# Relative attention, then six layers of windowed attention and gated feed-forward

A Trainium2 kernel in raw Bass, and a series of changes to it. Each change is traced through the code, then its result is given.

The kernel computes a relative-position attention into `total`, then runs six layers on `state`, and finally adds the two. Within a layer, attention is a software pipeline over 32 tiles of 128 tokens: each call of `slot` works on up to four tiles at different ages, with PE, ACT, DVE, GpSimd and sync each running its own `slot`. The feed-forward part walks four pairs of sequences; `feed_forward` calls a begin for pair 0 and then `step(old, new)`, so the normalisation of one pair overlaps the hidden layer of the pair before. In the layers all matrix products go through the eight banks of `PS`, which are reused many times in a slot or step. Within the layers counted semaphores order the engines, with thresholds computed from the layer, sequence, tile or pair number.

## The inputs

The reference program's inputs, by name, type and shape:

~~~text
L0_attn_x: float32 [8, 512, 128]
L0_attn_W_q: float32 [128, 128]
L0_attn_b_q: float32 [128]
L0_attn_W_k: float32 [128, 128]
L0_attn_b_k: float32 [128]
L0_attn_W_v: float32 [128, 128]
L0_attn_b_v: float32 [128]
L0_attn_W_o: float32 [128, 128]
L0_attn_b_o: float32 [128]
L0_attn_rel_k_table: float32 [5, 8]
L0_attn_rel_v_table: float32 [5, 8]
L0_ffn_Wqkv: float32 [6, 128, 3072]
L0_ffn_q_scale: float32 [6, 64]
L0_ffn_k_scale: float32 [6, 64]
L0_ffn_Wo: float32 [6, 1024, 128]
L0_ffn_ln_g: float32 [6, 128]
L0_ffn_ln_b: float32 [6, 128]
L0_ffn_W1: float32 [6, 128, 682]
L0_ffn_b1: float32 [6, 682]
L0_ffn_W2: float32 [6, 341, 128]
L0_ffn_b2: float32 [6, 128]
~~~

## The kernel

This version passes the check below. Parts that the changes do not touch are left out, as marked.

~~~python
from contextlib import ExitStack
import numpy as np
import concourse.bass as bass
from concourse import mybir
from concourse.alu_op_type import AluOpType as ALU
F32 = mybir.dt.float32
F32R = mybir.dt.float32r
BF16 = mybir.dt.bfloat16
I32 = mybir.dt.int32
ACT = mybir.ActivationFunctionType
X = mybir.AxisListType.X
P = 128
B, N, D = 8, 512, 128
TPS = N // P
H = 16
HA = D // H
HB = 64
INNER = H * HB
W = 32
NW = P // W
PAIRS = H // 2
LAYERS = 6
FF = int(D * 4 * 2 / 3)
FC = [(0, 128), (128, 128), (256, FF - 256)]
MASKED = -1.0e30
SCALE_A = float(np.float32(1.0) / np.sqrt(np.float32(HA)))
RSQRT_SEED = float(0x5F3759DF)
HB1 = HB + 1
C_ID = 0
C_ROPE = C_ID + P
C_MQ = C_ROPE + 4 * TPS * HB
C_MQ0 = C_MQ + 2 * W
C_FAR = C_MQ0 + 2 * W
C_NEAR = C_FAR + P + 1
C_PART = C_NEAR + H
NCONST = C_PART + 4
# ... lines 37 to 67 left out
def bc(ap, where, n):
    ap = ap.unsqueeze(where)
    return ap.broadcast_to([n if i == where else m for i, m in enumerate(ap.shape)])
def rsqrt_steps(dve, sem, count, y, x, half_x, tmp):
    def step(instruction):
        nonlocal count
        count = count + 1
        instruction.then_inc(sem, 1)
# ... lines 76 to 86 left out
RSQRT_OPS = 3 + 3 * 3
def norm_and_constants(nc, x, const, state, rank, eps):
    with ExitStack() as ctx:
        sb = lambda n, s, d=F32: ctx.enter_context(nc.sbuf_tensor(n, s, d))
        sem = lambda n: ctx.enter_context(nc.semaphore(n))
        NT = B * TPS
# ... lines 93 to 104 left out
        def _(sp):
            sp.dma_start(tiles, x.rearrange("s (t p) d -> p (s t) d", p=P)).then_inc(x_in, 16)
            sp.dma_start(rank["const"][:], const).then_inc(const_in, 16)
        @block.gpsimd
        def _(pool):
            pool.memset(rank["mean_w"][:], 1.0 / D).then_inc(const_made, 1)
            pool.wait_ge(const_in, 16)
            pool.tensor_copy(rank["id_bf"][:], rank["const"][:, C_ID:C_ID + P]).then_inc(const_made, 1)
            pool.tensor_copy(rank["mask_bf"][:], rank["const"][:, C_MQ:C_NEAR]).then_inc(const_made, 1)
            pool.wait_ge(const_made, 3)
# ... lines 115 to 132 left out
def relative_attention(nc, x, Wq, bq, Wk, bk, Wv, bv, Wo, bo, rel_k, rel_v, state, total, rank):
    with ExitStack() as ctx:
        sb = lambda n, s, d=F32: ctx.enter_context(nc.sbuf_tensor(n, s, d))
        sem = lambda n: ctx.enter_context(nc.semaphore(n))
        G = 4
        NG = H // G
# ... lines 139 to 172 left out
        S = ctx.enter_context(nc.psum_tensor("a_S", [P, 4, 512], F32))
        PT = ctx.enter_context(nc.psum_tensor("a_PT", [P, 2, 512], F32))
        O = ctx.enter_context(nc.psum_tensor("a_O", [P, NG, P], F32))
        M = ctx.enter_context(nc.psum_tensor("a_M", [P, 512], F32))
        SUMS, TURNED, Y = slice(0, 9 * H), slice(160, 160 + P), slice(288, 288 + D)
# ... lines 178 to 208 left out
        NPAIR = TPS * PAIRS
        def region(qt):
            return (0, P, 1) if qt == 0 else (P * qt - 1, P + 1, 0)
# ... lines 212 to 230 left out
            def load_xa(s):
                sp.dma_start(xa[:], state[:, bass.ds(s, 1), :, :].rearrange("p a t d -> p (a t) d")).then_inc(xa_in, 16)
            def load_xo(s):
                sp.dma_start(xo[:], x[bass.ds(s, 1), :, :].rearrange("a (t p) d -> p (a t) d", p=P)).then_inc(xo_in, 16)
# ... lines 235 to 241 left out
        PAR = 16 * (4 * (2 + 3 * G) + 3 + 1 + 4 + 2)
# ... lines 243 to 274 left out
            def near_products(s, qt):
                if qt >= 2:
                    pe.wait_ge(near_ready, 6 * (s * TPS + qt - 1))
                pe.matmul(S[:, 2 + qt % 2, 0:3 * D], xT[:, 1 + P * qt:1 + P * (qt + 1)], w_all[:], start=True, stop=True)
                pe.matmul(PT[:, qt % 2, 0:2 * D], xT[:, P * qt:P * (qt + 1)], w_all[:, D:3 * D],
                          start=True, stop=True).then_inc(near_mm, 1)
# ... lines 281 to 295 left out
            def turn_weights(s, n):
                qt = n // PAIRS
                for j in range(2):
                    pe.wait_ge(exped, 2 * (s * NPAIR + n) + j + 1)
                    if n:
                        pe.wait_ge((flip_dve, flip_act)[j], s * NPAIR + n)
                    for kt in range(qt + 1):
                        last = pe.transpose(PT[:, j, P * kt:P * (kt + 1)],
                                            probs[:, 2 * (n % 2) + j, P * kt:P * (kt + 1)], ident)
                    last.then_inc(flipped, 1)
# ... lines 306 to 319 left out
            def turn_sums(s, qt):
                u = s * TPS + qt
                pe.wait_ge(sums_out, u + 1)
                pe.wait_ge(seq_done, u + 1)
                keep = ident.rearrange("p (h c) -> p h c", h=G)[:, :, 0:HA + 1]
                for g in range(NG):
                    last = pe.matmul(M[:, 36 * g:36 * (g + 1)], sumsT[:, g, :], keep, start=True, stop=True,
                                     skip_group_check=True)
                last.then_inc(sums_turned, 1)
            def turn_output(s, qt):
                pe.wait_ge(fin, 4 * (s * TPS + qt) + 4)
                pe.transpose(M[:, TURNED], on[:], ident).then_inc(on_T, 1)
            def project_output(s, qt):
                pe.wait_ge(oT_ready, s * TPS + qt + 1)
                pe.matmul(M[:, Y], oT[:], wo[:], start=True, stop=True).then_inc(y_mm, 1)
# ... lines 335 to 385 left out
            def turn_output(s, qt):
                act.wait_ge(on_T, s * TPS + qt + 1)
                act.activation(oT[:], M[:, TURNED], ACT.Copy).then_inc(oT_ready, 1)
            def copy_sums(s, qt):
                act.wait_ge(summed, s * NPAIR + (qt + 1) * PAIRS)
                act.activation(sumsT[:], O[:], ACT.Copy).then_inc(sums_out, 1)
# ... lines 392 to 425 left out
        def _(dve):
# ... lines 427 to 450 left out
            def add_output(s, qt):
                dve.wait_ge(y_mm, s * TPS + qt + 1)
                if qt == 0:
                    dve.wait_ge(bias_made, 8 + 1 + s)
                dve.tensor_tensor(total[:, bass.ds(s, 1), qt, :], M[:, Y].unsqueeze(1),
                                  xo[:, qt, :].unsqueeze(1), ALU.add).then_inc(seq_done, 1)
            dve.memset(rden[:], 0.0).then_inc(seq_done, 1)
            with dve.Fori(0, B) as s:
# ... lines 459 to 487 left out
                for n in range(NPAIR):
# ... lines 489 to 500 left out
                    if at == PAIRS - 1:
                        dve.wait_ge(nm_ready, s * NPAIR + n + 1)
                        for i in range(2):
                            dve.scalar_tensor_tensor(d01[:, i, :], s01[:, i, qt, :], SCALE_A, nm[:, qt % 2, :],
                                                     ALU.mult, ALU.add).then_inc(d01_ready, 1)
                normalize(s, TPS - 1)
                add_output(s, TPS - 1)
            dve.wait_ge(seq_done, B * TPS + 1)
def windowed_layers(nc, Wqkv, qs, ks, Wout, ln_g, ln_b, W1, b1, W2, b2, state, total, rank, out):
    with ExitStack() as ctx:
        sb = lambda n, s, d=F32: ctx.enter_context(nc.sbuf_tensor(n, s, d))
        sem = lambda n: ctx.enter_context(nc.semaphore(n))
# ... lines 513 to 555 left out
        PS = ctx.enter_context(nc.psum_tensor("PS", [P, 8, 512], F32))
# ... lines 557 to 559 left out
        RN_OPS = RSQRT_OPS + 1
        FFW_IN = 16 * (1 + 3 * 3 + 2 + 1)
        VS_IN = 16 * 8
        def placed(par, w):
            return ((0, None, 1, 2), (0, 1, 2, None))[par][w]
        made = sem("made")
# ... lines 566 to 585 left out
        qT_made, kT_made = sem("qT_made"), sem("kT_made")
        v_made = sem("v_made")
        s_mm = sem("s_mm")
        m_made = sem("m_made")
        e_made = sem("e_made")
        pw_made = sem("pw_made")
        pt_mm, pT_made = sem("pt_mm"), sem("pT_made")
        xf_begun = sem("xf_begun")
        pv_begun = sem("pv_begun")
        pv_half = sem("pv_half")
        pv_mm = sem("pv_mm")
        rden_made, on_made = sem("rden_made"), sem("on_made")
        ot_mm = sem("ot_mm")
        oT_made = sem("oT_made")
        y_mm = sem("y_mm")
        attn_done = sem("attn_done")
        ft_mm, fsf_made, mean_mm, cen_made = sem("ft_mm"), sem("fsf_made"), sem("mean_mm"), sem("cen_made")
        sqf_made, var_mm, f_chain, rb_mm = sem("sqf_made"), sem("var_mm"), sem("f_chain"), sem("rb_mm")
        xn_made, fh_made, fl_made, b2_made = sem("xn_made"), sem("fh_made"), sem("fl_made"), sem("b2_made")
# ... lines 605 to 610 left out
        def attention(eng, lay, slot):
            for t in range(TPS):
                slot(lay, 0, t, range(t + 1))
            with eng.Fori(1, B) as s:
                for t in range(TPS):
                    slot(lay, s, t, range(4))
            for t in range(3):
                slot(lay, B, t, range(t + 1, 4))
        def number(lay, s, t):
            return lay * (B * TPS) + s * TPS + t
        def before(s, t, n=1):
            return (s, t - n) if t >= n else (s - 1, t - n + TPS)
        def feed_forward(eng, begin, step):
            begin(0)
            with eng.Fori(0, B // 2 - 1) as i:
                step(i, i + 1)
            step(B // 2 - 1, None)
        @block.sync
        def _(sp):
            def load_attention(lay):
                sp.dma_start(w_raw, Wqkv[bass.ds(lay, 1), :, :].rearrange("a c n -> (a c) n")).then_inc(raw_in, 16)
                sp.dma_start(w_out[:], Wout[bass.ds(lay, 1), :, :].rearrange("a (j p) d -> p (a j) d", p=P)).then_inc(wout_in, 16)
                for i, v in enumerate((qs, ks)):
                    v = v[bass.ds(lay, 1), :]
                    wide = v.broadcast_to([P, HB])
                    sp.dma_start(qk_scale[:, 2 * i, :], wide).then_inc(scale_in, 16)
                    sp.dma_start(qk_scale[:, 2 * i + 1, 0:32], wide[:, 32:64]).then_inc(scale_in, 16)
                    sp.dma_start(qk_scale[:, 2 * i + 1, 32:64], wide[:, 0:32]).then_inc(scale_in, 16)
            def load_ffn(lay):
                sp.dma_start(w1_raw[:], W1[bass.ds(lay, 1), :, :].rearrange("a c n -> (a c) n")).then_inc(ffw_in, 16)
                for j, (o, w) in enumerate(FC):
                    sp.dma_start(w2[0:w, j, :], W2[bass.ds(lay, 1), o:o + w, :].rearrange("a c n -> (a c) n")).then_inc(ffw_in, 16)
                    for i in range(2):
                        sp.dma_start(b1c[0:w, i, j:j + 1],
                                     b1[bass.ds(lay, 1), FF * i + o:FF * i + o + w].rearrange("a c -> c a"),
                                     allow_slow_non_contiguous=True).then_inc(ffw_in, 16)
                for i, v in enumerate((ln_g, ln_b)):
                    sp.dma_start(gbc[:, i:i + 1], v[bass.ds(lay, 1), :].rearrange("a c -> c a"),
                                 allow_slow_non_contiguous=True).then_inc(ffw_in, 16)
                sp.dma_start(b2r[:], b2[bass.ds(lay, 1), :].broadcast_to([P, D])).then_inc(ffw_in, 16)
            def layer(lay, prefetch):
                sp.wait_ge(ffn_done, lay * B + B)
                load_ffn(lay)
                def slot(lay, s, t, ages):
                    T = number(lay, s, t)
                    sm, tm = before(s, t)
                    if 0 in ages:
                        if t == 0:
                            sp.wait_ge(ffn_done, lay * B + s + 1)
                        sp.wait_ge(attn_done, T + 1)
                        src = state[:, bass.ds(s, 1), t, :].rearrange("p a d -> p (a d)")
                        sp.dma_start(xcur[:, t, :], src).then_inc(x_in[t], 16)
                    if 1 in ages:
                        sp.wait_ge(v_made, 2 * T)
                        sp.wait_ge(pv_mm, T)
                        now, last = tm % 2, 1 - tm % 2
                        for par in range(2):
                            r = 2 * W * par
                            for to, tile, at, n in [(r, last, P - W, W)] + [(r + W, now, 0, W)]:
                                sp.dma_start(vs[to:to + n, now, 0, :, :], va[at:at + n, tile, par, :, :]).then_inc(vs_in[now], 16)
                            for w in range(1, NW):
                                k = placed(par, w)
                                if k is not None:
                                    sp.dma_start(vs[r:r + 2 * W, now, k, :, :],
                                                 va[W * (w - 1):W * (w + 1), now, par, :, :]).then_inc(vs_in[now], 16)
                attention(sp, lay, slot)
                if prefetch:
                    sp.wait_ge(attn_done, lay * (B * TPS) + B * TPS + TPS)
                    load_attention(lay + 1)
                def source(i, a):
                    return state[:, bass.ds(i * 2 + a, 1), :, :].rearrange("p a t d -> p (a t) d")
                def load(i):
                    sp.sem_inc(xf_begun, 1)
                    for a in range(2):
                        sp.wait_ge(ft_mm, lay * B + i * 2 + a + 1)
                        sp.dma_start(xf[:, a, :, :], source(i, a)).then_inc(xf_in[a], 16)
                def step(old, new):
                    if new is not None:
                        load(new)
                    for a in range(2):
                        sp.wait_ge(ffn_done, lay * B + old * 2 + a + B - 1)
                        sp.dma_start(xr[:, a, :, :], source(old, a)).then_inc(xr_in[a], 16)
                sp.wait_ge(attn_done, lay * (B * TPS) + B * TPS + TPS)
                feed_forward(sp, load, step)
            sp.wait_ge(made, 5)
            load_attention(0)
            with sp.Fori(0, LAYERS - 1) as lay:
                layer(lay, True)
            layer(LAYERS - 1, False)
            for s in range(B):
                sp.wait_ge(totaled, s + 1)
                sp.dma_start(out[s].rearrange("(t p) d -> p t d", p=P), total[:, s, :, :]).then_inc(out_done, 16)
            sp.wait_ge(out_done, 16 * B)
        @block.gpsimd
        def _(pool):
            pool.memset(zeros[:], 0.0).then_inc(made, 1)
            pool.memset(va[:], 1.0).then_inc(made, 1)
            pool.memset(fsf[:, :, 0:1], 0.0).then_inc(made, 1)
            pool.memset(kT[:], 0.0).then_inc(made, 1)
            pool.memset(b1c[:], 0.0).then_inc(made, 1)
            def layer(lay):
                pool.wait_ge(scale_in, 96 * lay + 96)
                pool.wait_ge(attn_done, lay * (B * TPS) + TPS)
                for i in range(4):
                    pool.tensor_tensor(rope[:, i, :, :],
                                       rank["const"][:, C_ROPE + i * TPS * HB:C_ROPE + (i + 1) * TPS * HB].rearrange("p (t d) -> p t d", t=TPS),
                                       bc(qk_scale[:, i, :], 1, TPS), ALU.mult).then_inc(rope_made, 1)
                def slot(lay, s, t, ages):
                    T = number(lay, s, t)
                    if 0 not in ages:
                        return
                    mine = t1[:, t % 2, :, :]
                    for i in range(2):
                        pool.wait_ge(t_made, 4 * T + 2 * i + 2)
                        pool.tensor_tensor(mine[:, i, :], mine[:, i, :], t2[:, i, :], ALU.add).then_inc(added, 1)
                    pool.wait_ge(kT_made, 4 * T)
                    none = bc(zeros[:], 2, 2)
                    left = none if t == 0 else kT[:, 1 - t % 2, :, :, P:P + W]
                    pool.tensor_tensor(kT[:, t % 2, :, :, 0:W], left, none, ALU.add).then_inc(carried, 1)
                    pool.wait_ge(rn_chain, (T + 1) * RN_OPS)
                    for i, done in enumerate((qn_made, kn_made)):
                        pool.wait_ge(added, 2 * T + i + 1)
                        h = mine[:, i, :].rearrange("p (h d) -> p h d", h=H)
                        pool.tensor_tensor(h, h, bc(rn[:, H * i:H * (i + 1)], 2, HB), ALU.mult).then_inc(done, 1)
                attention(pool, lay, slot)
                def norm(i):
                    for a in range(2):
                        pool.wait_ge(cen_made, lay * B + i * 2 + a + 1)
                        pool.tensor_tensor(sqf[:, a, :], cen[:, a, :], cen[:, a, :], ALU.mult).then_inc(sqf_made, 1)
                def step(old, new):
                    if new is not None:
                        norm(new)
                    pool.wait_ge(ffw_in, FFW_IN * lay + FFW_IN)
                    for a in range(2):
                        pool.wait_ge(xr_in[a], 16 * (lay * (B // 2) + old) + 16)
                        pool.tensor_tensor(xr[:, a, :, :], xr[:, a, :, :], bc(b2r[:], 1, TPS), ALU.add).then_inc(b2_made, 1)
                feed_forward(pool, norm, step)
            with pool.Fori(0, LAYERS) as lay:
                layer(lay)
        @block.tensor
        def _(pe):
            def split_matmul(out, hi, lo, w_hi, w_lo):
                pe.matmul(out, hi, w_hi, start=True, stop=False)
                pe.matmul(out, lo, w_hi, start=False, stop=False)
                return pe.matmul(out, hi, w_lo, start=False, stop=True)
            def project(i, bank, t, done):
                for c in range(2):
                    cols = slice(INNER * i + 512 * c, INNER * i + 512 * (c + 1))
                    last = split_matmul(PS[:, bank + c, :], xh[:, t % 2, :], xl[:, t % 2, :], w_hi[:, cols], w_lo[:, cols])
                last.then_inc(done, 1)
            def turn_tile(i, bank, t, done):
                for j in range(PAIRS):
                    last = pe.transpose(PS[:, bank + j // 4, P * (j % 4):P * (j % 4 + 1)],
                                        t1[:, t % 2, i, P * j:P * (j + 1)], ident)
                last.then_inc(done, 1)
            def score_pairs(t, pairs):
                for pair in pairs:
                    for w in range(NW):
                        last = pe.matmul(PS[W * w:W * (w + 1), 6 + pair // 4, P * (pair % 4):P * (pair % 4 + 1)],
                                         qT[:, pair, W * w:W * (w + 1)],
                                         kT[:, t % 2, pair, :, W * w:W * (w + 2)],
                                         start=False, stop=True, skip_group_check=True)
                return last
            def slot(lay, s, t, ages):
                T = number(lay, s, t)
                (s1, tile1), (s2, tile2) = before(s, t, 1), before(s, t, 2)
                if 0 in ages:
                    if 3 not in ages:
                        pe.wait_ge(t_made, 4 * T)
                    pe.wait_ge(x_in[t], 16 * (lay * B + s) + 16)
                    pe.transpose(PS[:, 3, 0:P], xcur[:, t, :], ident).then_inc(xt_mm, 1)
# ... lines 782 to 791 left out
                if 1 in ages:
                    pe.wait_ge(v_made, 2 * T)
                    pe.wait_ge(attn_done, T + 2)
                    pe.wait_ge(qn_made, T)
                    turn_tile(0, 4, tile1, qt_mm)
# ... lines 797 to 800 left out
                if 0 in ages:
                    if 1 in ages:
                        pe.wait_ge(qT_made, 2 * T)
                    project(2, 4, t, v_mm)
                if 2 in ages:
                    if 0 in ages:
                        pe.wait_ge(t_made, 4 * T + 2)
                    for c in range(2):
                        pe.wait_ge(pw_made, 2 * (T - 2) + c + 1)
# ... lines 810 to 813 left out
                if 1 in ages:
                    pe.wait_ge(qT_made, 2 * T)
                    pe.wait_ge(kT_made, 4 * T)
                    pe.wait_ge(carried, T)
                    for par in range(2):
                        pe.matmul(PS[:, 6 + par, :], id_bf[:], bc(mask_q[tile1], 1, PAIRS),
                                  start=True, stop=False, skip_group_check=True)
                    score_pairs(tile1, range(0, 2))
                if 2 in ages:
                    pe.wait_ge(vs_in[tile2 % 2], VS_IN * (lay * (B * 2) + s2 * 2 + tile2 // 2) + VS_IN)
                    pe.wait_ge(pT_made, 2 * (T - 1))
                    pe.sem_inc(pv_begun, 1)
                    for c, done in enumerate((pv_half, pv_mm)):
                        if c == 1 and 0 in ages:
                            pe.wait_ge(t_made, 4 * T + 4)
                            pe.sem_inc(pv_begun, 1)
                        for pair in range(4 * c, 4 * (c + 1)):
                            for par in range(2):
                                rows = slice(2 * W * par, 2 * W * (par + 1))
                                for w in range(NW):
                                    k = placed(par, w)
                                    v = va[rows, tile2 % 2, par, pair, :] if k is None else vs[rows, tile2 % 2, k, pair, :]
                                    last = pe.matmul(PS[W * w:W * (w + 1), 2 * c + par, HB1 * (pair % 4):HB1 * (pair % 4 + 1)],
                                                     pT[rows, pair, W * w:W * (w + 1)], v, start=True, stop=True,
                                                     skip_group_check=True)
                        last.then_inc(done, 1)
                if 1 in ages:
                    score_pairs(tile1, range(2, 5))
                if 2 in ages:
                    if 0 in ages:
                        pe.wait_ge(v_made, 2 * T + 2)
                    pe.wait_ge(on_made, 2 * T)
                    for c in range(2):
                        for j in range(4):
                            last = pe.transpose(PS[:, 4 + c, P * j:P * (j + 1)],
                                                on[:, 4 * c + j, :, :].rearrange("p r d -> p (r d)"), ident)
                        last.then_inc(ot_mm, 1)
                if 1 in ages:
                    score_pairs(tile1, range(5, PAIRS)).then_inc(s_mm, 1)
            def feed(lay):
                def turn(i, a):
                    pe.wait_ge(xf_in[a], 16 * (lay * (B // 2) + i) + 16)
                    pe.wait_ge(ffn_done, lay * B + i * 2 + a + B - 3)
                    for t in range(TPS):
                        last = pe.transpose(PS[:, (0, 6)[a], P * t:P * (t + 1)], xf[:, a, t, :], ident)
                    last.then_inc(ft_mm, 1)
                def mean(i, a):
                    pe.wait_ge(fsf_made, 2 * (lay * B + i * 2 + a) + 2)
                    pe.matmul(PS[:, (1, 7)[a], :], mean_w[:], fsf[:, a, 0:N], start=True, stop=True).then_inc(mean_mm, 1)
                def variance(i, a):
                    pe.wait_ge(sqf_made, lay * B + i * 2 + a + 1)
                    for t in range(TPS):
                        last = pe.matmul(PS[:, 1, TPS * a + t:TPS * a + t + 1], sqf[:, a, P * t:P * (t + 1)], mean_w[:, 0:1],
                                         start=True, stop=True, skip_group_check=True)
                    last.then_inc(var_mm, 1)
                def spread(i, a):
                    pe.wait_ge(f_chain, (lay * (B // 2) + i + 1) * RN_OPS)
                    for t in range(TPS):
                        last = pe.matmul(PS[:, (1, 7)[a], P * t:P * (t + 1)], rstd[:, TPS * a + t:TPS * a + t + 1].broadcast_to([P, P]),
                                         ident, start=True, stop=True, skip_group_check=True)
                    last.then_inc(rb_mm, 1)
                def hidden(i, a, j):
                    U = lay * B + i * 2 + a
# ... lines 877 to 879 left out
                    for k, (sem_read, done) in enumerate(((gel_made, g_mm), (h_made, a_mm))):
                        bank = 2 + (6 * a + 2 * j + k) % 4
                        pe.wait_ge(sem_read, 3 * U + j)
                        cols = slice(FF * (1 - k) + o, FF * (1 - k) + o + w)
                        split_matmul(PS[0:w, bank, :], w1_hi[:, cols], w1_lo[:, cols], fh[:, a, :], fl[:, a, :]).then_inc(done, 1)
                def output(i, a):
                    pe.wait_ge(h_made, 3 * (lay * B + i * 2 + a) + 4)
                    for t in range(TPS):
                        for j, (o, w) in enumerate(FC):
                            last = pe.matmul(PS[:, (0, 6)[a], P * t:P * (t + 1)], hT[0:w, a, j, P * t:P * (t + 1)],
                                             w2[0:w, j, :], start=(j == 0), stop=(j == 2), skip_group_check=True)
                    last.then_inc(y2_mm, 1)
                def begin(new):
                    for stage in (turn, mean, variance, spread):
                        stage(new, 0)
                        stage(new, 1)
                def step(old, new):
                    def both(stage):
                        if new is not None:
                            stage(new, 0)
                            stage(new, 1)
                    both(turn)
                    hidden(old, 0, 0)
                    hidden(old, 0, 1)
                    pe.wait_ge(fl_made, lay * B + old * 2 + 2)
                    both(mean)
                    hidden(old, 0, 2)
                    hidden(old, 1, 0)
                    both(variance)
                    output(old, 0)
                    hidden(old, 1, 1)
                    hidden(old, 1, 2)
                    both(spread)
                    output(old, 1)
                pe.wait_ge(attn_done, lay * (B * TPS) + B * TPS + TPS)
                pe.wait_ge(hi1_made, lay + 1)
                pe.wait_ge(lo1_made, lay + 1)
# ... lines 917 to 919 left out
            with pe.Fori(0, LAYERS) as lay:
                pe.wait_ge(ffn_done, lay * B + B)
                pe.wait_ge(hi_made, 3 * lay + 3)
                pe.wait_ge(lo_made, 3 * lay + 3)
# ... lines 924 to 927 left out
        def _(act):
            copy = lambda o, i: act.activation(o, i, ACT.Copy)
            def slot(lay, s, t, ages):
                T = number(lay, s, t)
                p = t % 2
                if 0 in ages:
                    act.wait_ge(xt_mm, T + 1)
                    act.wait_ge(xl_made, T + 1)
                    act.wait_ge(xsf_made, 3 * T)
                    copy(xsf[0:64, p, 0:P], PS[0:64, 3, 0:P]).then_inc(xsf_made, 1)
                    copy(xsf[64:P, p, 1:P + 1], PS[64:P, 3, 0:P]).then_inc(xsf_made, 1)
                    copy(xsf[64:P, p, 0:1], zeros[64:P, 0, 0:1] if t == 0 else xsf[64:P, 1 - p, P:P + 1]).then_inc(xsf_made, 1)
                    act.wait_ge(ss_made, 2 * T)
                    act.wait_ge(q_mm, T + 1)
                    for c in range(2):
                        act.activation(sq[:, 0, 512 * c:512 * (c + 1)], PS[:, c, :], ACT.Square).then_inc(sq_made, 1)
                if 2 in ages:
                    act.wait_ge(pt_mm, 2 * (T - 2))
                    for c in range(2):
                        act.wait_ge(e_made, 2 * (T - 2) + c + 1)
                        act.activation(pw[:, 8 * c:8 * (c + 1), :], e[:, 8 * c:8 * (c + 1), :], ACT.Exp).then_inc(pw_made, 1)
                if 1 in ages:
                    act.wait_ge(qt_mm, T + 1)
                    for c in range(2):
                        copy(qT[:, 4 * c:4 * (c + 1), :], PS[:, 4 + c, :].rearrange("p (j q) -> p j q", j=4)).then_inc(qT_made, 1)
                if 0 in ages:
                    act.wait_ge(k_mm, T + 1)
                    for c in range(2):
                        act.activation(sq[:, 1, 512 * c:512 * (c + 1)], PS[:, 2 + c, :], ACT.Square).then_inc(sq_made, 1)
                if 1 in ages:
                    act.wait_ge(kt_mm, T + 1)
                    for c in range(2):
                        for par in range(2):
                            rows = slice(HB * par, HB * (par + 1))
                            copy(kT[rows, 1 - p, 4 * c:4 * (c + 1), par, W:],
                                 PS[rows, 6 + c, :].rearrange("p (j q) -> p j q", j=4)).then_inc(kT_made, 1)
                if 2 in ages:
                    act.wait_ge(pv_mm, T)
                    for c in range(2):
                        act.wait_ge(pt_mm, 2 * (T - 2) + c + 1)
                        copy(pT[:, 4 * c:4 * (c + 1), :], PS[:, c, :].rearrange("p (j q) -> p j q", j=4)).then_inc(pT_made, 1)
                if 0 in ages:
                    act.wait_ge(v_mm, T + 3)
                    act.wait_ge(pv_mm, T + 1)
                    if t:
                        act.wait_ge(vs_in[1 - p], VS_IN * (lay * (B * 2) + s * 2 + (t - 1) // 2) + VS_IN)
# ... lines 974 to 978 left out
                if 2 in ages:
                    for c in range(2):
                        act.wait_ge(ot_mm, 2 * T - 1 + c)
                        act.wait_ge(y_mm, T)
                        copy(oT[:, 4 * c:4 * (c + 1), :],
                             PS[:, 4 + c, :].rearrange("p (j q) -> p j q", j=4)).then_inc(oT_made, 1)
            def feed(lay):
                def shift(i):
                    for a in range(2):
                        act.wait_ge(ft_mm, lay * B + i * 2 + a + 3)
                        copy(fsf[0:64, a, 0:N], PS[0:64, (0, 6)[a], :]).then_inc(fsf_made, 1)
                        copy(fsf[64:P, a, 1:N + 1], PS[64:P, (0, 6)[a], :]).then_inc(fsf_made, 1)
                def step(old, new):
                    if new is not None:
                        shift(new)
                    for a in range(2):
                        for j, (o, w) in enumerate(FC):
                            C = (lay * B + old * 2 + a) * 3 + j
                            act.wait_ge(g_mm, C + 1)
                            act.wait_ge(h_made, C)
                            act.activation(gel[0:w, (3 * a + j) % 2, :], PS[0:w, 2 + (6 * a + 2 * j) % 4, :], ACT.Gelu,
                                           bias=b1c[0:w, 1, j:j + 1]).then_inc(gel_made, 1)
                feed_forward(act, shift, step)
            act.wait_ge(made, 5)
            copy(credit[:, 15:16], zeros[:, 0, 0:1]).then_inc(gel_made, 1)
            with act.Fori(0, LAYERS) as lay:
                act.wait_ge(raw_in, 16 * lay + 16)
                act.wait_ge(ffn_done, lay * B + B)
                for i in range(3):
                    copy(w_hi[:, INNER * i:INNER * (i + 1)], w_raw[:, INNER * i:INNER * (i + 1)]).then_inc(hi_made, 1)
                attention(act, lay, slot)
                act.wait_ge(ffw_in, FFW_IN * lay + FFW_IN)
                copy(w1_hi[:], w1_raw[:]).then_inc(hi1_made, 1)
                feed(lay)
        @block.vector
        def _(dve):
            def slot(lay, s, t, ages):
                T = number(lay, s, t)
# ... lines 1017 to 1024 left out
                if 2 in ages:
                    dve.wait_ge(s_mm, T - 1)
                    dve.tensor_reduce(m[:], PS[:, 6:8, :].rearrange("p b (h k) -> p (b h) k", h=8), X, ALU.max).then_inc(m_made, 1)
                    dve.wait_ge(m_made, T - 1)
                    dve.wait_ge(pw_made, 2 * (T - 2))
                    for c in range(2):
                        hs = slice(8 * c, 8 * (c + 1))
                        dve.tensor_tensor(e[:, hs, :], PS[:, 6 + c, :].rearrange("p (h k) -> p h k", h=8),
                                          bc(m[:, hs], 2, 2 * W), ALU.subtract).then_inc(e_made, 1)
                if 3 in ages:
                    dve.wait_ge(y_mm, T)
                    dve.tensor_tensor(state[:, bass.ds(s3, 1), tile3, :], PS[:, 4, 0:D].unsqueeze(1),
                                      xcur[:, tile3, :].unsqueeze(1), ALU.add).then_inc(attn_done, 1)
                if 0 in ages:
                    dve.wait_ge(kt_mm, T)
                    dve.wait_ge(added, 2 * T)
                    for i in range(2):
                        for c in range(2):
# ... lines 1043 to 1046 left out
                            o2 = t2[:, i, cols].rearrange("p (h d) -> p h d", h=8)
                            dve.tensor_tensor(o1, src, bc(rope[:, 2 * i, t, :], 1, 8), ALU.mult)
                            dve.tensor_tensor(o2[:, :, 0:32], src[:, :, 32:64], bc(rope[:, 2 * i + 1, t, 0:32], 1, 8), ALU.mult)
                            dve.tensor_tensor(o2[:, :, 32:64], src[:, :, 0:32], bc(rope[:, 2 * i + 1, t, 32:64], 1, 8),
                                              ALU.mult).then_inc(t_made, 1)
                    for i in range(2):
                        dve.tensor_reduce(ss[:, H * i:H * (i + 1)], sq[:, i, :].rearrange("p (h d) -> p h d", h=H),
                                          X, ALU.add).then_inc(ss_made, 1)
                if 2 in ages:
                    for c in range(2):
                        if c == 0:
                            dve.wait_ge(pv_half, T - 1)
                            dve.wait_ge(ot_mm, 2 * T - 2)
                        else:
                            dve.wait_ge(pv_mm, T + 1)
                        o = PS[:, 2 * c:2 * c + 2, 0:4 * HB1].rearrange("p r (j e) -> p r j e", e=HB1)
                        pairs = slice(4 * c, 4 * (c + 1))
                        dve.reciprocal(rden[:, :, pairs], o[:, :, :, HB]).then_inc(rden_made, 1)
                        dve.wait_ge(rden_made, 2 * (T - 2) + c + 1)
                        dve.tensor_tensor(on[:, pairs, :, :].rearrange("p j r d -> p r j d"), o[:, :, :, 0:HB],
                                          bc(rden[:, :, pairs], 3, HB), ALU.mult).then_inc(on_made, 1)
                if 0 in ages:
                    dve.wait_ge(ss_made, 2 * T + 2)
                    dve.wait_ge(kn_made, T)
                    dve.tensor_scalar(ss[:], ss[:], 1e-24, None, ALU.max).then_inc(rn_chain, 1)
                    dve.wait_ge(rn_chain, T * RN_OPS + 1)
                    rsqrt_steps(dve, rn_chain, T * RN_OPS + 1, rn[:], ss[:], half_ss[:], rn_tmp[:])
            def feed(lay):
                def center(i, a):
                    U = lay * B + i * 2 + a
                    dve.wait_ge(fsf_made, 2 * U + 2)
                    dve.wait_ge(mean_mm, U + 1)
                    dve.tensor_tensor(cen[:, a, :], fsf[:, a, 0:N], PS[:, (1, 7)[a], :], ALU.subtract).then_inc(cen_made, 1)
                def deviations(i):
                    V = lay * (B // 2) + i
                    dve.wait_ge(var_mm, lay * B + i * 2 + 2)
                    dve.tensor_scalar(var[:], PS[:, 1, 0:2 * TPS], 1e-5, None, ALU.add).then_inc(f_chain, 1)
                    dve.wait_ge(f_chain, V * RN_OPS + 1)
                    rsqrt_steps(dve, f_chain, V * RN_OPS + 1, rstd[:], var[:], half_v[:], f_tmp[:])
                def norm(i, a):
                    U = lay * B + i * 2 + a
                    dve.wait_ge(rb_mm, U + 1)
                    dve.wait_ge(ffw_in, FFW_IN * lay + FFW_IN)
                    dve.tensor_tensor(cen[:, a, :], cen[:, a, :], PS[:, (1, 7)[a], :], ALU.mult).then_inc(xn_made, 1)
                    dve.wait_ge(xn_made, 2 * U + 1)
                    dve.tensor_scalar(cen[:, a, :], cen[:, a, :], gbc[:, 0:1], gbc[:, 1:2], ALU.mult, ALU.add).then_inc(xn_made, 1)
                    dve.wait_ge(xn_made, 2 * U + 2)
                    dve.tensor_copy(fh[:, a, :], cen[:, a, :]).then_inc(fh_made, 1)
                    dve.wait_ge(fh_made, U + 1)
                    dve.tensor_tensor(fl[:, a, :], cen[:, a, :], fh[:, a, :].bitcast(F32), ALU.subtract).then_inc(fl_made, 1)
                def hidden(i, a, j):
                    U = lay * B + i * 2 + a
                    o, w = FC[j]
                    dve.wait_ge(a_mm, 3 * U + j + 1)
                    dve.wait_ge(gel_made, 3 * U + j + 2)
                    dve.scalar_tensor_tensor(hT[0:w, a, j, :], PS[0:w, 2 + (6 * a + 2 * j + 1) % 4, :],
                                             b1c[0:w, 0, j:j + 1], gel[0:w, (3 * a + j) % 2, :],
                                             ALU.add, ALU.mult).then_inc(h_made, 1)
                def finish(i, a):
                    U = lay * B + i * 2 + a
                    dve.wait_ge(y2_mm, U + 1)
                    dve.wait_ge(b2_made, U + 1)
                    dve.tensor_tensor(state[:, bass.ds(i * 2 + a, 1), :, :].rearrange("p a t d -> p (a t) d"),
                                      PS[:, (0, 6)[a], :].rearrange("p (t d) -> p t d", t=TPS),
                                      xr[:, a, :, :], ALU.add).then_inc(ffn_done, 1)
                def begin(new):
                    center(new, 0)
                    center(new, 1)
                    deviations(new)
                    norm(new, 0)
                    norm(new, 1)
                def step(old, new):
                    hidden(old, 0, 0)
                    hidden(old, 0, 1)
                    if new is not None:
                        center(new, 0)
                        center(new, 1)
                    hidden(old, 0, 2)
                    hidden(old, 1, 0)
                    if new is not None:
                        deviations(new)
                    finish(old, 0)
                    hidden(old, 1, 1)
                    hidden(old, 1, 2)
                    if new is not None:
                        norm(new, 0)
                        norm(new, 1)
                    finish(old, 1)
# ... lines 1135 to 1140 left out
            with dve.Fori(0, LAYERS) as lay:
# ... lines 1142 to 1149 left out
                feed(lay)
            dve.wait_ge(ffn_done, LAYERS * B + B)
            for s in range(B):
                dve.tensor_tensor(total[:, s, :, :], total[:, s, :, :], state[:, s, :, :], ALU.add).then_inc(totaled, 1)
def build(nc, x, Wq, bq, Wk, bk, Wv, bv, Wo, bo, rel_k, rel_v, Wqkv, qs, ks, Wout, ln_g, ln_b,
          W1, b1, W2, b2, const, out, only=None):
    with ExitStack() as ctx:
        sb = lambda n, s, d=F32: ctx.enter_context(nc.sbuf_tensor(n, s, d))
# ... lines 1158 to 1163 left out
        if only == "A":
            with nc.semaphore("z") as z, nc.Block() as block:
                @block.sync
                def _(sp):
                    sp.dma_start(out.rearrange("s (t p) d -> p (s t) d", p=P), total[:].rearrange("p s t d -> p (s t) d")).then_inc(z, 16)
                    sp.wait_ge(z, 16)
            return
        windowed_layers(nc, Wqkv, qs, ks, Wout, ln_g, ln_b, W1, b1, W2, b2, state, total, rank, out)
_INS = ["x", "W_q", "b_q", "W_k", "b_k", "W_v", "b_v", "W_o", "b_o", "rel_k_table", "rel_v_table"]
_INS = ["L0_attn_" + n for n in _INS] + ["L0_ffn_" + n for n in (
    "Wqkv", "q_scale", "k_scale", "Wo", "ln_g", "ln_b", "W1", "b1", "W2", "b2")]
def kernel(**inputs):
# ... lines 1176 to 1179 left out
    for name in _INS + ["const"]:
        a = constants() if name == "const" else np.ascontiguousarray(inputs[name])
        arrays["in_" + name] = a
        args.append(nc.dram_tensor("in_" + name, a.shape, mybir.dt.from_np(a.dtype), kind="ExternalInput").ap())
    args.append(nc.dram_tensor("out_0", (B, N, D), F32, kind="ExternalOutput").ap())
# ... lines 1185 to 1187 left out
~~~

## The check

Each version is built for the chip and then run in the instruction-level simulator with its race detector on. The run must end, and the outputs must be finite and agree with the reference within bounds. A version can fail by a data race (a PSUM bank conflict among them), a semaphore race, a deadlock, NaN or inf, wrong values, a read of memory that it has not written, or a refusal by the build. The simulator fills memory that was never written with NaN and refuses most reads of bytes that still belong to an earlier tile.

## Change 1, to the kernel above

~~~diff
--- before.py
+++ after.py
@@ -737,14 +737,11 @@
                     for a in range(2):
                         pool.wait_ge(cen_made, lay * B + i * 2 + a + 1)
                         pool.tensor_tensor(sqf[:, a, :], cen[:, a, :], cen[:, a, :], ALU.mult).then_inc(sqf_made, 1)
-                def step(old, new):
-                    if new is not None:
-                        norm(new)
                     pool.wait_ge(ffw_in, FFW_IN * lay + FFW_IN)
                     for a in range(2):
-                        pool.wait_ge(xr_in[a], 16 * (lay * (B // 2) + old) + 16)
+                        pool.wait_ge(xr_in[a], 16 * (lay * (B // 2) + i) + 16)
                         pool.tensor_tensor(xr[:, a, :, :], xr[:, a, :, :], bc(b2r[:], 1, TPS), ALU.add).then_inc(b2_made, 1)
-                feed_forward(pool, norm, step)
+                feed_forward(pool, norm, lambda old, new: None if new is None else norm(new))
             with pool.Fori(0, LAYERS) as lay:
                 layer(lay)
         @block.tensor
~~~

The GpSimd addition of `b2r` into `xr` moves from `step`, where it served pair `old`, into `norm(i)`, where it follows the squaring of the same pair `i`, one step earlier. Two things are to be checked: whether every `xr_in` wait in `norm` can be met by loads that sync issues without needing later GpSimd work, and whether each `finish` reads `xr` with its own pair's bias added.

Sync loads `xr` for pair i+1 behind `load(i + 2)`. That `load` waits on `ft_mm` for the turns of pair i+1, and the `xr` load waits on `ffn_done` for `finish(i, a)`. This finish needs `output(i, a)`, which PE issues after `both(variance)` for pair i+1, and `b2_made` for pair i. `norm(i + 1)` issues both squares above its `xr_in` waits, and the adds of pair i ended `norm(i)`. Every wait is met by GpSimd work already issued. For pair 0 the load needs the end of the layer's attention, the turns in `begin(0)` and the previous layer's finishes, and no later GpSimd work. For pair 3 it comes from `step(B // 2 - 1, None)`.

`xr_in[a]` rises by 16 once per pair, four pairs a layer, so `16 * (lay * (B // 2) + i) + 16` names the load of pair i. `b2_made` rises once per (i, a) in order, and `finish` waits on `U + 1`, its own add. The next load into `xr[:, a, :, :]` waits for that finish, so each finish reads its own biased pair.

Verdict: it passes the check.

Result: the version passed the check.

## Change 2, on top of change 1

~~~diff
--- before.py
+++ after.py
@@ -677,21 +677,17 @@
                 if prefetch:
                     sp.wait_ge(attn_done, lay * (B * TPS) + B * TPS + TPS)
                     load_attention(lay + 1)
-                def source(i, a):
-                    return state[:, bass.ds(i * 2 + a, 1), :, :].rearrange("p a t d -> p (a t) d")
                 def load(i):
+                    sp.wait_ge(attn_done, lay * (B * TPS) + B * TPS + TPS)
                     sp.sem_inc(xf_begun, 1)
+                    src = [state[:, bass.ds(i * 2 + a, 1), :, :].rearrange("p a t d -> p (a t) d") for a in range(2)]
                     for a in range(2):
                         sp.wait_ge(ft_mm, lay * B + i * 2 + a + 1)
-                        sp.dma_start(xf[:, a, :, :], source(i, a)).then_inc(xf_in[a], 16)
-                def step(old, new):
-                    if new is not None:
-                        load(new)
+                        sp.dma_start(xf[:, a, :, :], src[a]).then_inc(xf_in[a], 16)
                     for a in range(2):
-                        sp.wait_ge(ffn_done, lay * B + old * 2 + a + B - 1)
-                        sp.dma_start(xr[:, a, :, :], source(old, a)).then_inc(xr_in[a], 16)
-                sp.wait_ge(attn_done, lay * (B * TPS) + B * TPS + TPS)
-                feed_forward(sp, load, step)
+                        sp.wait_ge(ffn_done, lay * B + i * 2 + a + B - 1)
+                        sp.dma_start(xr[:, a, :, :], src[a]).then_inc(xr_in[a], 16)
+                feed_forward(sp, load, lambda old, new: None if new is None else load(new))
             sp.wait_ge(made, 5)
             load_attention(0)
             with sp.Fori(0, LAYERS - 1) as lay:
~~~

The sync engine's `load(i)` now waits on `attn_done` and fills both `xf` and `xr` for pair `i`, and the separate `step` that loaded `xr` for `old` is gone. Two things are to be checked: whether each `xr` load lands only after the previous pair's `finish` has read that buffer, and whether the `ffn_done` waits ahead of the next pair's `xf` load can always be met.

The closing wait `dve.wait_ge(ffn_done, LAYERS * B + B)` follows 48 finishes, so `ffn_done` runs 8 ahead of them. The threshold `lay * B + i * 2 + a + B - 1` therefore asks for `lay * 8 + 2 * i + a - 1` finishes, the last being `finish(i - 1, a)`, or pair 3 of the layer before when i is 0. That finish reads `xr` after waiting on `b2_made`, so both the add and the read are over when the load is issued.

Sync's order is now `xf` 0, `xr` 0, `xf` 1, `xr` 1. The `xf` load of pair i+1 stands behind waits for `finish(i - 1, a)`. Those finishes need the `xf` of pair i, issued higher in the same `load(i)`, the squares of pair i, which `norm(i)` issues above its `xr_in` wait, and `b2_made` from `norm(i - 1)`. Nothing there needs `xr` of pair i. PE's `turn` of pair i+1 waits on the same `ffn_done` number anyway. The `attn_done` threshold is one constant per layer and stays met.

Verdict: it passes the check.

Result: the version passed the check.

## Change 3, on top of change 2

~~~diff
--- before.py
+++ after.py
@@ -733,11 +733,14 @@
                     for a in range(2):
                         pool.wait_ge(cen_made, lay * B + i * 2 + a + 1)
                         pool.tensor_tensor(sqf[:, a, :], cen[:, a, :], cen[:, a, :], ALU.mult).then_inc(sqf_made, 1)
+                def step(old, new):
+                    if new is not None:
+                        norm(new)
                     pool.wait_ge(ffw_in, FFW_IN * lay + FFW_IN)
                     for a in range(2):
-                        pool.wait_ge(xr_in[a], 16 * (lay * (B // 2) + i) + 16)
+                        pool.wait_ge(xr_in[a], 16 * (lay * (B // 2) + old) + 16)
                         pool.tensor_tensor(xr[:, a, :, :], xr[:, a, :, :], bc(b2r[:], 1, TPS), ALU.add).then_inc(b2_made, 1)
-                feed_forward(pool, norm, lambda old, new: None if new is None else norm(new))
+                feed_forward(pool, norm, step)
             with pool.Fori(0, LAYERS) as lay:
                 layer(lay)
         @block.tensor
~~~

The GpSimd addition of `b2r` into `xr` moves from `norm` into a new `step`, which first runs `norm(new)` and then adds for pair `old`, while sync's `load` is unchanged. Two things are to be checked: whether `xr` still holds pair `old` when `step` adds to it, and whether `norm(new)` can finish without needing the `b2_made` increments that now follow it.

GpSimd's `step` waits on `xr_in[a]` at `16 * (lay * (B // 2) + old) + 16`, which is the load of pair `old`, one load of 16 per pair. Sync's next load into `xr[:, a, :, :]` stands in `load(old + 1)` and waits on `ffn_done` at `lay * B + (old + 1) * 2 + a + B - 1`. With the base of 8 this means `finish(old, a)` is done. That finish waits on `b2_made` at `U + 1`, the very add in `step`. So `xr` holds pair `old` from its load through the add to the finish.

`norm(new)` waits on `cen_made`. DVE issues `center(new, 0)` and `center(new, 1)` above `finish(old, 0)`, the first instruction that needs `b2_made` of `old`. `center` needs `turn`, `shift` and `mean` of `new`. `turn` needs the `xf` load, which on sync stands behind waits for `finish(old - 1, a)`; GpSimd made the adds for those in the preceding step. `mean` stands behind `fl_made` of `old`, from DVE's preceding step. No link uses the adds that follow `norm(new)`.

Verdict: it passes the check.

Result: the version passed the check.
